# A change to a kernel

A Trainium2 kernel in raw Bass. Each change is traced through the code before it is run; then its result is given, and at the end why.

## The reference

~~~python
import numpy as np
import jax
import jax.numpy as jnp
def _softmax(x, axis=-1):
    return jax.nn.softmax(x, axis=axis)
def _gelu(x):
    return jax.nn.gelu(x, approximate=True)
def _silu(x):
    return jax.nn.silu(x)
def _sigmoid(x):
    return jax.nn.sigmoid(x)
def _layernorm(x, axis=-1, eps=1e-05):
    m = jnp.mean(x, axis=axis, keepdims=True)
    v = jnp.var(x, axis=axis, keepdims=True)
    return (x - m) / jnp.sqrt(v + eps)
def _scatter_add(tgt, idx, src, axis=0):
    return tgt.at[idx].add(src)
def _segment_sum(src, seg, n):
    return jax.ops.segment_sum(src, seg, n)
kernel_name = 'mk_prb_d1_jaxref_r4_553093'
def setup_inputs(seed: int=0):
    np.random.seed(seed)
    _w = jnp.asarray
    def _L0_attn_setup():
        import jax, jax.numpy as jnp
        import numpy as np
        B, N, D_IN, D_OUT, H = (2, 512, 256, 256, 16)
        HEAD_DIM = D_OUT // H
        key = jax.random.key(seed)
        ks = jax.random.split(key, 8)
        s = 0.02
        return {'x': jax.random.normal(ks[0], (B, N, D_IN), dtype=jnp.float32), 'Wq': jax.random.normal(ks[1], (D_IN, D_OUT), dtype=jnp.float32) * s, 'Wk': jax.random.normal(ks[2], (D_IN, D_OUT), dtype=jnp.float32) * s, 'Wv': jax.random.normal(ks[3], (D_IN, D_OUT), dtype=jnp.float32) * s, 'Wo': jax.random.normal(ks[4], (D_OUT, D_OUT), dtype=jnp.float32) * s, 'bo': jnp.zeros((D_OUT,), dtype=jnp.float32), 'w': jax.random.uniform(ks[5], (H,), dtype=jnp.float32), 'v': jax.random.uniform(ks[6], (H,), dtype=jnp.float32)}
    _L0_attn_in = _L0_attn_setup()
    def _L0_ffn_setup():
        import jax, jax.numpy as jnp
        import numpy as np
        E = 8
        TOPK = 2
        SCALE = 2.0
        key = jax.random.key(seed)
        ks = jax.random.split(key, 12)
        B, S, D, F, R = (2, 128, 256, 1024, 16)
        w = lambda k, shp: jax.random.normal(k, shp, dtype=jnp.float32) * 0.02
        return {'hidden_states': jax.random.normal(ks[0], (B, S, D), dtype=jnp.float32), 'gate_w': w(ks[1], (E, D)), 'w_gate': w(ks[2], (F, D)), 'w_up': w(ks[3], (F, D)), 'w_down': w(ks[4], (D, F)), 'A1': w(ks[5], (E, R, D)), 'B1': w(ks[6], (E, F, R)), 'A3': w(ks[7], (E, R, D)), 'B3': w(ks[8], (E, F, R)), 'A2': w(ks[9], (E, R, F)), 'B2': w(ks[10], (E, D, R))}
    _L0_ffn_in = _L0_ffn_setup()
    _d = {'L0_attn_x': _L0_attn_in['x'], 'L0_attn_Wq': _L0_attn_in['Wq'], 'L0_attn_Wk': _L0_attn_in['Wk'], 'L0_attn_Wv': _L0_attn_in['Wv'], 'L0_attn_Wo': _L0_attn_in['Wo'], 'L0_attn_bo': _L0_attn_in['bo'], 'L0_attn_w': _L0_attn_in['w'], 'L0_attn_v': _L0_attn_in['v'], 'L0_ffn_gate_w': _L0_ffn_in['gate_w'], 'L0_ffn_w_gate': _L0_ffn_in['w_gate'], 'L0_ffn_w_up': _L0_ffn_in['w_up'], 'L0_ffn_w_down': _L0_ffn_in['w_down'], 'L0_ffn_A1': _L0_ffn_in['A1'], 'L0_ffn_B1': _L0_ffn_in['B1'], 'L0_ffn_A3': _L0_ffn_in['A3'], 'L0_ffn_B3': _L0_ffn_in['B3'], 'L0_ffn_A2': _L0_ffn_in['A2'], 'L0_ffn_B2': _L0_ffn_in['B2']}
    _x0 = _d['L0_attn_x']
    _d['L0_attn_x'] = jax.random.normal(jax.random.fold_in(jax.random.key(seed), 1), (4, 2048, 256), dtype=_x0.dtype)
    del _x0
    return _d
def reference(L0_attn_x, L0_attn_Wq, L0_attn_Wk, L0_attn_Wv, L0_attn_Wo, L0_attn_bo, L0_attn_w, L0_attn_v, L0_ffn_gate_w, L0_ffn_w_gate, L0_ffn_w_up, L0_ffn_w_down, L0_ffn_A1, L0_ffn_B1, L0_ffn_A3, L0_ffn_B3, L0_ffn_A2, L0_ffn_B2):
    def _L0_attn_ref(x, Wq, Wk, Wv, Wo, bo, w, v):
        import jax, jax.numpy as jnp
        import numpy as np
        B, N, D_IN, D_OUT, H = (2, 512, 256, 256, 16)
        HEAD_DIM = D_OUT // H
        b, n, _ = x.shape
        h = w.shape[0]
        hd = Wq.shape[1] // h
        def proj(W):
            return (x @ W).reshape(b, n, h, hd).transpose(0, 2, 1, 3)
        q, k, val = (proj(Wq), proj(Wk), proj(Wv))
        pos = jnp.arange(n)
        R = jnp.abs(pos[:, None] - pos[None, :]).astype(x.dtype)
        wv = w[:, None, None]
        vv = v[:, None, None]
        R_hat = (1.0 + jnp.exp(vv)) / (1.0 + jnp.exp(vv - wv * R))
        scores = jax.nn.relu(jnp.einsum('bhqd,bhkd->bhqk', q, k)) * R_hat[None]
        causal = jnp.triu(jnp.ones((n, n), dtype=bool), k=1)
        scores = jnp.where(causal[None, None], -jnp.inf, scores)
        attn = jax.nn.softmax(scores / np.sqrt(hd).astype(x.dtype), axis=-1)
        ctx = jnp.einsum('bhqk,bhkd->bhqd', attn, val)
        ctx = ctx.transpose(0, 2, 1, 3).reshape(b, n, h * hd)
        return ctx @ Wo + bo
    def _L0_ffn_ref(hidden_states, gate_w, w_gate, w_up, w_down, A1, B1, A3, B3, A2, B2):
        import jax, jax.numpy as jnp
        import numpy as np
        E = 8
        TOPK = 2
        SCALE = 2.0
        B, S, D = hidden_states.shape
        x = hidden_states.reshape(-1, D)
        N = x.shape[0]
        probs = jax.nn.softmax(x @ gate_w.T, axis=-1)
        vals, idx = jax.lax.top_k(probs, TOPK)
        rw = vals / jnp.sum(vals, axis=-1, keepdims=True)
        weight = jnp.zeros((N, E), x.dtype).at[jnp.arange(N)[:, None], idx].add(rw)
        common_w1 = x @ w_gate.T
        common_w3 = x @ w_up.T
        d1 = jnp.einsum('enr,efr->enf', jnp.einsum('nd,erd->enr', x, A1), B1) * SCALE
        d3 = jnp.einsum('enr,efr->enf', jnp.einsum('nd,erd->enr', x, A3), B3) * SCALE
        act = jax.nn.silu(common_w1[None] + d1) * (common_w3[None] + d3)
        out = jnp.einsum('ne,enf->nf', weight, act) @ w_down.T
        z = jnp.einsum('enf,erf->enr', act, A2)
        out = out + jnp.einsum('ne,enr,edr->nd', weight, z, B2) * SCALE
        return out.reshape(B, S, D)
    x = L0_attn_x
    xn = _layernorm(x, axis=-1)
    x = x + _L0_attn_ref(xn, L0_attn_Wq, L0_attn_Wk, L0_attn_Wv, L0_attn_Wo, L0_attn_bo, L0_attn_w, L0_attn_v) + _L0_ffn_ref(xn, L0_ffn_gate_w, L0_ffn_w_gate, L0_ffn_w_up, L0_ffn_w_down, L0_ffn_A1, L0_ffn_B1, L0_ffn_A3, L0_ffn_B3, L0_ffn_A2, L0_ffn_B2)
    return x
_drawn_inputs = setup_inputs
def setup_inputs(seed=0):
    import zlib
    import numpy as np
    out = dict(_drawn_inputs(seed))
    spreads = {'L0_attn_bo': (0.0, 2.0)}
    factors = {'L0_attn_Wq': 8.0,
     'L0_attn_Wk': 8.0,
     'L0_attn_Wv': 8.0,
     'L0_attn_Wo': 8.0,
     'L0_attn_w': 8.0,
     'L0_attn_v': 8.0,
     'L0_ffn_gate_w': 8.0,
     'L0_ffn_A1': 8.0,
     'L0_ffn_B1': 8.0,
     'L0_ffn_A3': 8.0,
     'L0_ffn_B3': 8.0,
     'L0_ffn_A2': 8.0,
     'L0_ffn_B2': 8.0}
    for name, (base, spread) in spreads.items():
        noise = np.random.default_rng([zlib.crc32(name.encode()), seed]).standard_normal(out[name].shape)
        drawn = base * np.exp(spread * noise) if base else spread * noise
        out[name] = jnp.asarray(drawn.astype(out[name].dtype))
    for name, factor in factors.items():
        out[name] = (out[name] * factor).astype(out[name].dtype)
    return out
~~~

## The kernel

This version passes the check below. Parts that the changes do not touch are left out, as marked.

~~~python
import concourse.bass as bass
from concourse import mybir
from contextlib import ExitStack
F32 = mybir.dt.float32
BF16 = mybir.dt.bfloat16
U32 = mybir.dt.uint32
ALU = mybir.AluOpType
ACT = mybir.ActivationFunctionType
P = 128
B, N, D = 4, 2048, 256
H, HD = 16, 16
F, E, R = 1024, 8, 16
ER = E * R
EPS = 1e-5
LORA_SCALE = 2.0
DT = D // P
FT = F // P
G = 512
GT = G // P
GB = N // G
TT = B * N // P
NP = 3
QK_STORES = 2 * DT * NP
PIECES = ["xT0", "xT1", "v0", "v1", "v2", "v3", "u0", "u1", "q0", "q1", "mask0", "mask1", "weight0", "weight1", "k0", "k1"]
NPC = len(PIECES)
JOBS = [(0, 0)] + [job for f in range(1, FT) for job in ((f, 0), (f - 1, 1))] + [(FT - 1, 1)]
NJ = len(JOBS)
JOB_AT = {job: n for n, job in enumerate(JOBS)}
PIECES_AFTER = {1: (0, 1)} | {n: (n,) for n in range(2, NJ)}
NG1 = B * GB
TABLE = P - 1 + N
ROWS = 8 * HD
class UnitLoads:
    def __init__(self, u, qx, kx, factor, v_ctx, q_parts, k_parts, table, v_dram, qk_in, factor_in, v_in):
        b, h = u // H, u % H
        self.qx, self.kx, self.factor, self.v_ctx = qx, kx, factor, v_ctx
        self.q = q_parts[h, :, :, b * N:(b + 1) * N].rearrange("a d t -> (a d) t")
        self.k = k_parts[h, :, :, b * N:(b + 1) * N]
        self.table_row = bass.AP(tensor=table.tensor, offset=h * TABLE, ap=[[1, P], [1, N]])
        self.v_rows = v_dram[b].rearrange("(t p) d -> p t d", p=P)
        self.qk_in, self.factor_in, self.v_in = qk_in, factor_in, v_in
    def load_qk(self, sp):
        sp.dma_start(self.qx[0:2 * NP * HD, :], self.q.unsqueeze(0).to_broadcast([2, NP * HD, N])).then_inc(self.qk_in, 16)
        sp.dma_start(self.qx[2 * NP * HD:ROWS, :], self.q[0:2 * HD, :]).then_inc(self.qk_in, 16)
        for a, (r0, r1) in enumerate(((0, 3), (3, 6), (6, 8))):
            sp.dma_start(self.kx[r0 * HD:r1 * HD, :], self.k[a:a + 1].to_broadcast([r1 - r0, HD, N])).then_inc(self.qk_in, 16)
    def load_factor(self, sp):
        sp.dma_start(self.factor[:], self.table_row).then_inc(self.factor_in, 16)
    def load_v(self, sp):
        sp.dma_start(self.v_ctx[:], self.v_rows).then_inc(self.v_in, 16)
def ffn_and_projections(nc, x, wq, wk, wv_router, bo, w, v, a13, wg, wu, b1, b3, wd, a2, b2, q_parts, k_parts, v_dram, y_dram, table, ident, early, unit0):
    ctx = ExitStack()
    with ctx:
        def sb(name, shape, dt=F32):
            return ctx.enter_context(nc.sbuf_tensor(name, shape, dt))
        def sem(name):
            return ctx.enter_context(nc.semaphore(name))
# ... lines 58 to 92 left out
        DC = N // P
# ... lines 94 to 97 left out
        ps = ctx.enter_context(nc.psum_tensor("ps", [P, 8, G], F32))
# ... lines 99 to 113 left out
        WEIGHT_LOADS = 7
# ... lines 115 to 117 left out
        def all_groups(engine, prepare, work):
            prepare(0, 0)
            with engine.Fori(0, NG1 // 2 - 1) as pair:
                for i in range(2):
                    work(2 * pair + i, i, True, True)
            work(NG1 - 2, 0, True, False)
            work(NG1 - 1, 1, False, False)
        @block.sync
        def _(sp):
            def load_x(g):
                sp.dma_start(x_sb, x_rows[bass.ds(g, 1)].rearrange("a p t d -> (a p) t d")).then_inc(x_in, 16)
            def store_prepared(g, i):
                for m in range(2 * DT):
                    sp.wait_ge(parts_done, g * (2 * DT) + m + 1)
                    dst = q_parts if m < DT else k_parts
                    heads = slice((m % DT) * H // DT, (m % DT + 1) * H // DT)
                    for a in range(NP):
                        sp.dma_start(dst[heads, a, :, bass.ds(g * G, G)], parts[:, m, a, :]).then_inc(qk_stored, 16)
                sp.wait_ge(piece_out, g * NPC + NPC)
                sp.dma_start(v_rows[bass.ds(g, 1)].rearrange("a p t d -> (a p) t d"), v_sb).then_inc(v_stored, 16)
            def prepare(g, i):
                sp.wait_ge(x_used, 1)
                load_x(1)
                store_prepared(g, i)
            def work(g, i, prepares, loads):
# ... lines 143 to 145 left out
                if prepares:
                    store_prepared(g + 1, 1 - i)
                else:
                    sp.wait_ge(x_used, NG1)
                    sp.wait_ge(piece_psum, (NG1 - 1) * NPC + 2)
# ... lines 151 to 191 left out
            def work(g, i, prepares, loads):
                for n, (f, s) in enumerate(JOBS):
                    pool.wait_ge(act_done, g * NJ + NJ + n - 2)
                    pool.wait_ge(silu_done, g * NJ + n + 1)
                    nc.gpsimd.tensor_tensor(silu_w[:, n % 3, :], silu[:, n % 3, :], weightT[i][:, s, :], ALU.mult).then_inc(silu_w_done, 1)
                    if s == 1 and f >= 1:
                        sum_slots(g, f - 1)
                sum_slots(g, FT - 1)
            def sum_slots(g, f):
                pool.wait_ge(act_done, g * NJ + NJ + JOB_AT[f, 1] + 1)
                pool.wait_ge(y_done, g * 2 + 2)
                nc.gpsimd.tensor_tensor(both[:, f, :], act[:, 0, f, :], act[:, 1, f, :], ALU.add).then_inc(both_done, 1)
            def prepare(g, i):
                pool.wait_ge(table_stored, 32)
            all_groups(pool, prepare, work)
        @block.scalar
        def _(act_e):
# ... lines 209 to 214 left out
            def std_dev(g):
                act_e.wait_ge(stats_done, g + 1)
                nc.scalar.activation(std[:], mean_var[:, :, 1], ACT.Sqrt, bias=eps_col[:]).then_inc(std_done, 1)
            def piece(g, i, k):
                name = PIECES[k]
                what, t = name[:-1], int(name[-1]) if name[-1].isdigit() else 0
                bank = ps[:, 6 + k % 2, :]
                if name == "q0":
# ... lines 223 to 226 left out
                if what in ("q", "k"):
                    m = t + (DT if what == "k" else 0)
                    if m >= 2:
                        act_e.wait_ge(rest_done, g * (2 * DT) + m - 1)
# ... lines 231 to 241 left out
                elif what == "weight":
                    last = copy(weightT[i][:, t, :], bank)
                else:
                    copy(logits[:, t, :], bank[:, D:D + E])
                    last = copy(v_sb[:, t, :], bank[:, 0:D])
                last.then_inc(piece_out, 1)
            def prepare(g, i):
                std_dev(g)
                for k in range(NPC):
                    piece(g, i, k)
            def work(g, i, prepares, loads):
                if prepares:
                    std_dev(g + 1)
                for n, (f, s) in enumerate(JOBS):
                    act_e.wait_ge(silu_w_done, g * NJ + NJ + n - 2)
                    act_e.wait_ge(h_psum, g * NJ + n + 1)
                    nc.scalar.activation(silu[:, n % 3, :], ps[:, 2 * (f % 3), :], ACT.Silu).then_inc(silu_done, 1)
                    for k in PIECES_AFTER.get(n, ()) if prepares else ():
                        piece(g + 1, 1 - i, k)
            all_groups(act_e, prepare, work)
        @block.vector
        def _(dve):
# ... lines 264 to 284 left out
            def decay_factors():
                dve.wait_ge(decay_exp, 2)
                nc.vector.tensor_scalar(factors, factors, 1.0, None, ALU.add).then_inc(decay_step, 1)
                dve.wait_ge(decay_step, 1)
                nc.vector.reciprocal(factors, factors).then_inc(decay_step, 1)
                dve.wait_ge(decay_step, 2)
                nc.vector.scalar_tensor_tensor(out=factors, in0=ev1.unsqueeze(2).to_broadcast([P, H, DC]), scalar=1.0, in1=factors, op0=ALU.add, op1=ALU.mult).then_inc(decay_step, 1)
            def start_y(g, i):
                dve.wait_ge(y_stored, g * 16 + 16)
                nc.vector.tensor_tensor(y_sb[i][:], x_sb, bo_sb[:].unsqueeze(1).to_broadcast([P, GT, D]), ALU.add).then_inc(x_used, 1)
            def split(g, m, out):
                if m == 0:
                    dve.wait_ge(qk_stored, g * (16 * QK_STORES) + 16)
                dve.wait_ge(piece_out, g * NPC + out + 1)
                nc.vector.tensor_copy(parts[:, m, 0, :], qk_f[:, m % 2, :]).then_inc(part1_done, 1)
                dve.wait_ge(part1_done, g * (2 * DT) + m + 1)
                nc.vector.tensor_tensor(rest[:, m % 2, :], qk_f[:, m % 2, :], parts[:, m, 0, :], ALU.subtract).then_inc(rest_done, 1)
                dve.wait_ge(rest_done, g * (2 * DT) + m + 1)
                nc.vector.tensor_copy(parts[:, m, 1, :], rest[:, m % 2, :]).then_inc(part2_done, 1)
                dve.wait_ge(part2_done, g * (2 * DT) + m + 1)
                nc.vector.tensor_tensor(parts[:, m, 2, :], rest[:, m % 2, :], parts[:, m, 1, :], ALU.subtract).then_inc(parts_done, 1)
            def experts(g):
                for t in range(GT):
                    nc.vector.max(top[:, t, :], logits[:, t, :]).then_inc(top_done, 1)
                dve.wait_ge(top_done, g * GT + GT)
                nc.vector.tensor_tensor(dlogit[:], top[:, :, 1], top[:, :, 0], ALU.subtract).then_inc(dl_done, 1)
                for t in range(GT):
                    last = nc.vector.max_index(top_at[:, t, :], top[:, t, :], logits[:, t, :])
                last.then_inc(at_done, 1)
                dve.wait_ge(at_done, g + 1)
                nc.vector.tensor_copy(chosen[:], top_at[:, :, 0:2]).then_inc(chosen_done, 1)
            def masks(g):
                dve.wait_ge(chosen_done, g + 1)
                for s in range(2):
                    for t in range(GT):
                        last = nc.vector.tensor_scalar(mask[:, s, t, :], expert_of[:], chosen[:, t, s:s + 1], None, ALU.is_equal)
                last.then_inc(mask_done, 1)
            def weights(g):
                dve.wait_ge(edl_done, g + 1)
                nc.vector.tensor_scalar(den[:], edl[:], 1.0, None, ALU.add).then_inc(den_done, 1)
                dve.wait_ge(den_done, g + 1)
                nc.vector.reciprocal(rw[:, 0, :], den[:]).then_inc(rw0_done, 1)
                dve.wait_ge(rw0_done, g + 1)
                nc.vector.tensor_tensor(rw[:, 1, :], edl[:], rw[:, 0, :], ALU.mult).then_inc(rw_done, 1)
                dve.wait_ge(rw_done, g + 1)
                nc.vector.tensor_copy(weight[:].rearrange("p s t c -> p (s t) c"),
                                      rw[:].rearrange("p s t -> p (s t)").unsqueeze(2).to_broadcast([P, 2 * GT, P])).then_inc(weight_done, 1)
            def masked(g, i):
                dve.wait_ge(piece_out, g * NPC + PIECES.index("mask1") + 1)
                nc.vector.tensor_tensor(dmask[:], maskT[i][:, 1, :], maskT[i][:, 0, :], ALU.subtract).then_inc(dmask_done, 1)
                for a in range(2):
                    nc.vector.tensor_tensor(loraT[i][:, 0, a, :], uT[:, a, :], maskT[i][:, 0, :], ALU.mult)
                dve.wait_ge(dmask_done, g + 1)
                for a in range(2):
                    last = nc.vector.tensor_tensor(loraT[i][:, 1, a, :], uT[:, a, :], dmask[:], ALU.mult)
                last.then_inc(lora_done, 1)
            EXPERTS_AT = 7
# ... lines 342 to 358 left out
            def work(g, i, prepares, loads):
                if prepares:
                    layer_norm(g + 1, 1 - i)
                for n, (f, s) in enumerate(JOBS):
# ... lines 363 to 365 left out
                    nc.vector.tensor_tensor(act[:, s, f, :], ps[:, 2 * (f % 3) + 1, :], silu_w[:, n % 3, :], ALU.mult).then_inc(act_done, 1)
                    for step in steps.get(n, ()) if prepares else ():
                        step(g + 1, 1 - i)
                for s, z in enumerate((z_a, z_b)):
# ... lines 370 to 379 left out
        def _(pe):
            mm = nc.tensor.matmul
            pe.wait_ge(consts, 3)
            def piece(g, i, k, first=False):
                name = PIECES[k]
                what, t = name[:-1], int(name[-1]) if name[-1].isdigit() else 0
                bank = ps[:, 6 + k % 2, :]
                if k < 2 and not first:
# ... lines 388 to 400 left out
                elif what in ("mask", "weight"):
                    pe.wait_ge(mask_done if what == "mask" else weight_done, g + 1)
                    src = mask if what == "mask" else weight
                    for n in range(GT):
                        last = nc.tensor.transpose(bank[:, n * P:(n + 1) * P], src[:, t, n, :], ident[:])
                else:
                    if first and t == 0:
                        pe.wait_ge(wv_router_in, 16)
# ... lines 409 to 413 left out
            def prepare(g, i):
                for k in range(NPC):
                    piece(g, i, k, first=True)
                pe.wait_ge(weights_in, 16 * WEIGHT_LOADS)
                pe.wait_ge(scaled, 3)
            def work(g, i, prepares, loads):
                pe.wait_ge(lora_done, g + 2)
                for n, (f, s) in enumerate(JOBS):
                    gate, up = ps[:, 2 * (f % 3), :], ps[:, 2 * (f % 3) + 1, :]
                    cols = slice(f * P, (f + 1) * P)
                    if s == 0:
                        if f >= 3:
                            pe.wait_ge(act_done, g * NJ + NJ + JOB_AT[f - 3, 1] + 1)
                        else:
                            pe.wait_ge(act_done, g * NJ + NJ)
                            if f == 2:
                                pe.wait_ge(zm_done, g * 2 + 2)
                        for w, b, out, a in ((wg_sb, b1_sb, gate, 0), (wu_sb, b3_sb, up, 1)):
                            for d in range(DT):
                                mm(out, w[:, d, cols], xnT[i][:, d, :], start=(d == 0), stop=False)
                            last = mm(out, b[:, cols], loraT[i][:, 0, a, :], start=False, stop=True)
                    else:
                        pe.wait_ge(act_done, g * NJ + NJ + JOB_AT[f, 0] + 1)
                        for b, out, a in ((b1_sb, gate, 0), (b3_sb, up, 1)):
                            last = mm(out, b[:, cols], loraT[i][:, 1, a, :], start=False, stop=True, skip_group_check=True)
                    last.then_inc(h_psum, 1)
                    for k in PIECES_AFTER.get(n, ()) if prepares else ():
                        piece(g + 1, 1 - i, k)
                pe.wait_ge(act_done, g * NJ + NJ + JOB_AT[FT - 3, 1] + 1)
                for s in range(2):
                    for f in range(FT):
                        if f >= FT - 2:
                            pe.wait_ge(act_done, g * NJ + NJ + JOB_AT[f, s] + 1)
                        last = mm(ps[:, 4 + s, :], a2_sb[:, f, :], act[:, s, f, :], start=(f == 0), stop=(f == FT - 1))
                    last.then_inc(z_psum, 1)
                if prepares:
                    pe.wait_ge(piece_out, (g + 1) * NPC + NPC)
                pe.wait_ge(both_done, g * FT + FT)
                for n in range(GT):
                    out, tile = ps[:, 6 + n // 2, (n % 2) * D:(n % 2 + 1) * D], slice(n * P, (n + 1) * P)
                    for f in range(FT):
                        mm(out, both[:, f, tile], wd_sb[:, f, :], start=(f == 0), stop=False)
                    if n == 0:
                        pe.wait_ge(z_done, g + 1)
                    last = mm(out, zT[:, tile], b2_sb[:], start=False, stop=True)
                    if n % 2:
                        last.then_inc(y_psum, 1)
            all_groups(pe, prepare, work)
QT = N // P
SLOT = 1024
CHUNK = 512
CB = CHUNK // P // 2
QW = 32
ROWS = 8 * HD
MASKED = -1e30
SM_SCALE = 1.0 / HD ** 0.5
TABLE = P - 1 + N
OG = G // P
QT = N // P
QUAD = 4
NQ = QT // QUAD
SLOT = 1024
CHUNK = QUAD * P
QW = 32
MASKED = -1e30
SM_SCALE = 1.0 / HD ** 0.5
NU = B * H
NTB = 3
NPAIR = 6
HALF = P // 2
NTOP = 32
SLOT_WORK = 75
SECOND_WORK = 126
def attention(nc, q_parts, k_parts, v_dram, y_dram, table, wo, ident, unit0, out):
    ctx = ExitStack()
    with ctx:
        def sb(name, shape, dt=F32):
            return ctx.enter_context(nc.sbuf_tensor(name, shape, dt))
        def sem(name):
            return ctx.enter_context(nc.semaphore(name))
        factor = [unit0.factor, sb("factor1", [P, N])]
        qx = [unit0.qx, sb("qx1", [P, N], BF16)]
        kx = [unit0.kx, sb("kx1", [P, N], BF16)]
        v_ctx = [unit0.v_ctx, sb("v_ctx1", [P, QT, D])]
        vx = [sb(f"vx{i}", [P, QT, QW]) for i in range(2)]
        rows = [sb(f"rows{i}", [P, QUAD, (i + 1) * QUAD * P]) for i in range(NQ)]
        top = sb("row_max", [P, NTOP])
        less_top = sb("less_top", [P, 2, QUAD])
        probs = [sb(f"probs{i}", [P, 2, CHUNK]) for i in range(NPAIR)]
        o_parts = [sb(f"o_parts{i}", [P, NQ, P]) for i in range(2)]
        o_t = [sb(f"o_t{i}", [P, QT, QW]) for i in range(2)]
        inv = sb("inv", [P, 2, QT])
        wo_sb = sb("wo_sb", [P, DT, D])
        ctxT = [sb(f"ctxT{i}", [P, DT, G]) for i in range(2)]
        y = [sb(f"y{i}", [P, GT, D]) for i in range(2)]
        ps = ctx.enter_context(nc.psum_tensor("ps_attn", [P, 8, G], F32))
        ACC = 4 + NTB
        const_step, consts = sem("const_step"), sem("a_consts")
        wo_in = sem("wo_in")
        v_in = [unit0.v_in, sem("v_in1")]
        y_in = [sem(f"y_in{i}") for i in range(2)]
        stored = [sem(f"stored{i}") for i in range(2)]
        qk_in = [unit0.qk_in, sem("qk_in1")]
        factor_in = [unit0.factor_in, sem("factor_in1")]
        vx_done = sem("vx_done")
        s_psum, scaled = sem("s_psum"), sem("s_scaled")
        row_done, diag_done = sem("row_done"), sem("diag_done")
        t_psum, t_read = sem("t_psum"), sem("t_read")
        negated, relu_done, clipped = sem("negated"), sem("relu_done"), sem("clipped")
        pv_done, o_done = sem("pv_done"), sem("o_done")
        inv_done, normed = sem("inv_done"), sem("normed")
        projected = sem("projected")
        NH = NQ // 2
        pairs = [(NQ - 1 - i, i) for i in range(NH)]
        strip = lambda q, r: r if q >= NH else QUAD - 1 - r
        tiles, slots, chunks = [], [], []
        for u in range(NU):
            for half, pair in enumerate(pairs):
                for q in pair:
                    for r in range(QUAD):
                        t = QUAD * q + r
                        first = (t + 2) // 2 * P if (t + 1) * P > SLOT else (t + 1) * P
                        slots += [(len(tiles), 0, first)] + [(len(tiles), first, (t + 1) * P - first)] * (first <= t * P)
                        tiles.append((u, q, r))
                    chunks += [(u, half, [(q, r, k) for r in range(QUAD)]) for k in range(QUAD * q + 1)]
                chunks += [(u, half, [(q, r, QUAD * q + i) for q, i in zip(pair, (i, QUAD - i)) for r in range(i, QUAD)]) for i in range(1, QUAD)]
        NS, NC = len(slots), len(chunks)
        assert all(sorted(strip(q, r) for q, r, k in blocks) == list(range(QUAD)) for u, half, blocks in chunks)
        tile_at = {uqr: n for n, uqr in enumerate(tiles)}
        first_slot = [next(s for s, x in enumerate(slots) if tiles[x[0]][0] == u) for u in range(NU)]
        last_slot = first_slot[1:] + [NS]
        last_slot = [s - 1 for s in last_slot]
        first_chunk = [next(c for c, x in enumerate(chunks) if x[0] == u) for u in range(NU)]
        last_chunk = [c - 1 for c in first_chunk[1:] + [NC]]
        chunk_at = {(u, *block): c for c, (u, half, blocks) in enumerate(chunks) for block in blocks}
        last_of_half = {(u, half): c for c, (u, half, blocks) in enumerate(chunks)}
        ends_tile = lambda s: s + 1 == NS or slots[s + 1][0] != slots[s][0]
        ACT_QUADS = (0,)
        by_act = [n for n, (u, q, r) in enumerate(tiles) if q in ACT_QUADS]
        clipped_at = {n: i + 1 for i, n in enumerate(by_act)}
        row_done_at = {n: i + 1 for i, n in enumerate(n for n in range(len(tiles)) if n not in clipped_at)}
        slot_of = {n: s for s, (n, k0, kn) in enumerate(slots)}
        relu_after, less_after = {}, {}
        for n in by_act:
            u, q, r = tiles[n]
            c = first_chunk[u] + (1, 13)[q] + 2 * r
            relu_after[c] = n
            less_after[c + 2] = n
        pace = [0]
        for s, (n, k0, kn) in enumerate(slots):
            second = SECOND_WORK + (k0 + kn) // 2 if ends_tile(s) and n not in clipped_at else 0
            pace.append(pace[-1] + SLOT_WORK + kn + second)
        def row_free(s):
            n, k0, kn = slots[s]
            u, q, r = tiles[n]
            return max(chunk_at[u - 1, q, r, k] for k in range(k0 // P, (k0 + kn) // P)) if u else -1
        freed = [max([-1] + [row_free(x) for x in range(max(0, s - 8), s)]) for s in range(NS)]
        BATCH, LAG_P, LAG_E, LAG_F = 2, 2, 0, 4
        LEAD = 0.68 * pace[-1] / NU
        batch_after = {c: range(c - LAG_P - BATCH + 1, c - LAG_P + 1) for c in range(BATCH - 1 + LAG_P, NC, BATCH)}
        batch_after[NC - 1] = range(max(max(ks) for ks in batch_after.values()) + 1, NC) if NC - 1 not in batch_after else range(min(batch_after[NC - 1]), NC)
        output_at = {k: c for c, ks in batch_after.items() for k in ks}
        boundary = lambda c: min(x for x in batch_after if x >= min(c, NC - 1))
        evac_after, fold_after, ctx_after, proj_after = {}, {}, {}, {}
        for u in range(NU):
            for half in range(2):
                c = output_at[last_of_half[u, half]]
                evac_after.setdefault(min((c + LAG_E) | 1, NC - 1), []).append((u, half))
            fold_after.setdefault(boundary(c + LAG_F), []).append(u)
        evacs_before = {c: sum(output_at[last_of_half[u, half]] < c for u in range(NU) for half in range(2)) for c in batch_after}
        for b in range(B):
            for g in range(GB):
                c = first_chunk[H * (b + 1) + 3 * g + 2] if b + 1 < B else NC
                for d in range(DT):
                    ctx_after.setdefault(boundary(c + 3 + 8 * d), []).append((b, g, d))
                for half in range(2):
                    proj_after.setdefault(boundary(c + 19 + 8 * half), []).append((b, g, half))
        made, made_at = 0, {}
        def next_slots(c, progress):
            nonlocal made
            first = made
            while made < NS and (pace[made] <= progress * pace[-1] / NC + LEAD or c == NC - 1) and (made < 2 or row_free(made - 2) <= c):
                made += 1
            return range(first, made)
        slots_first, slots_between = next_slots(-1, 0), {}
        outputs = 0
        for c in range(NC):
            for k in batch_after.get(c, ()):
                slots_between[k] = next_slots(c, outputs)
                outputs += 1
            made_at[c] = made
        assert made == NS
        norm_before, add_after = {}, {}
        for c, us in fold_after.items():
            if c < NC - 1:
                norm_before.setdefault(min(made_at[c] + 2, NS), []).extend(us)
        for c, ks in proj_after.items():
            if c < NC - 1:
                add_after.setdefault(made_at[c] - 1, []).extend(ks)
        ring, read_count = [], {}
        for c in range(NC):
            if c % 2:
                ring += [("half", (c // 2, h)) for h in range(2)]
            if c < NC - 1:
                ring += [("fold", u) for u in fold_after.get(c, ())]
                ring += [("ctx", k) for k in ctx_after.get(c, ())]
                ring += [("proj", k) for k in proj_after.get(c, ())]
        ring.append(("fold", NU - 1))
        for g in range(GB):
            ring += [("ctx", (B - 1, g, d)) for d in range(DT)]
            if g:
                ring += [("proj", (B - 1, g - 1, half)) for half in range(2)]
        ring += [("proj", (B - 1, GB - 1, half)) for half in range(2)]
        ring_at = {x: i for i, x in enumerate(ring)}
        counts = {"read": 0, "proj": 0}
        for kind, i in ring:
            what = "proj" if kind == "proj" else "read"
            counts[what] += 1
            read_count[kind, i] = counts[what]
        assert len(ring_at) == len(ring) and read_count["proj", (B - 1, GB - 1, 1)] == B * GB * 2
        def bank_of(kind, i):
            return ps[:, 4 + ring_at[kind, i] % NTB, :]
        def wait_for_bank(pe, kind, i):
            at = ring_at[kind, i] - NTB
            if at >= 0:
                was = ring[at]
                pe.wait_ge(projected if was[0] == "proj" else t_read, read_count[was])
        LOADS = 5
        v_rows = [v_dram[b].rearrange("(t p) d -> p t d", p=P) for b in range(B)]
        y_rows = y_dram.rearrange("b (g t p) d -> b g p t d", p=P, t=GT)
        out_rows = out.rearrange("b (g t p) d -> b g p t d", p=P, t=GT)
        block = ctx.enter_context(nc.Block())
        @block.sync
        def _(sp):
            def unit(u):
                return UnitLoads(u, qx[u % 2], kx[u % 2], factor[u % 2], v_ctx[u // H % 2], q_parts, k_parts, table, v_dram, qk_in[u % 2], factor_in[u % 2], v_in[u // H % 2])
            def load_y(b, g):
                n = b * GB + g
                if n >= 2:
                    sp.wait_ge(stored[n % 2], 16 * (n // 2))
                sp.dma_start(y[n % 2][:], y_rows[b, g]).then_inc(y_in[n % 2], 16)
            def store(b, g):
                n = b * GB + g
                sp.wait_ge(projected, 2 * n + 2)
                sp.dma_start(out_rows[b, g], y[n % 2][:]).then_inc(stored[n % 2], 16)
            unit(1).load_factor(sp)
            unit(1).load_qk(sp)
            sp.dma_start(wo_sb[:], wo.rearrange("(t p) c -> p t c", p=P)).then_inc(wo_in, 16)
            for g in range(2):
                load_y(0, g)
            unit(H).load_v(sp)
            for u in range(2, NU):
                sp.wait_ge(s_psum, last_slot[u - 2] + 1)
                unit(u).load_qk(sp)
                sp.wait_ge(scaled, last_slot[u - 2] + 1)
                unit(u).load_factor(sp)
                b, i = u // H - 1, u % H
                if b >= 0 and i >= 5 and (i - 5) % 3 == 0:
                    g = (i - 5) // 3
                    store(b, g)
                    n = b * GB + g + 2
                    load_y(n // GB, n % GB)
                if b >= 0 and i == 15 and b + 2 < B:
                    sp.wait_ge(t_read, read_count["ctx", (b, GB - 1, DT - 1)])
                    unit((b + 2) * H).load_v(sp)
            for g in range(GB):
                store(B - 1, g)
                if g + 2 < GB:
                    load_y(B - 1, g + 2)
            for i in range(2):
                sp.wait_ge(stored[i], 16 * (B * GB // 2))
        @block.gpsimd
        def _(pool):
            for i in range(2):
                nc.gpsimd.memset(vx[i][:], 0.0).then_inc(const_step, 1)
            pool.wait_ge(const_step, 2)
            for i in range(2):
                nc.gpsimd.memset(vx[i][:, :, HD:HD + 1], 1.0).then_inc(consts, 1)
            pool.wait_ge(consts, 2)
            for n, (u, q, r) in enumerate(tiles):
                b, h, t = u // H, u % H, QUAD * q + r
                if n % QT == 0:
                    if h == 0:
                        pool.wait_ge(v_in[b % 2], 16 * (b // 2 + 1))
                    if u >= 2:
                        pool.wait_ge(pv_done, last_chunk[u - 2] + 1)
                    nc.gpsimd.tensor_copy(vx[u % 2][:, :, 0:HD], v_ctx[b % 2][:, :, h * HD:(h + 1) * HD]).then_inc(vx_done, 1)
                diag = rows[q][:, r, t * P:(t + 1) * P]
                if n in clipped_at:
                    pool.wait_ge(clipped, clipped_at[n])
                else:
                    pool.wait_ge(row_done, row_done_at[n])
                nc.gpsimd.affine_select(out=diag, in_=diag, compare_op=ALU.is_ge, fill=MASKED, base=0,
                                        pattern=[[-1, P]], channel_multiplier=1).then_inc(diag_done, 1)
        @block.scalar
        def _(act_e):
            def read(kind, i, dst, src, func, scale=1.0):
                act_e.wait_ge(t_psum, ring_at[kind, i] + 1)
                nc.scalar.activation(dst, src, func, scale=scale).then_inc(t_read, 1)
            def exponent(j, h):
                if j >= NPAIR:
                    act_e.wait_ge(pv_done, 2 * (j - NPAIR) + 2)
                read("half", (j, h), probs[j % NPAIR][:, h, :], bank_of("half", (j, h)), ACT.Exp, SM_SCALE)
            def negate(n):
                s = slot_of[n]
                act_e.wait_ge(scaled, s + QUAD)
                nc.scalar.activation(less_top[:, (clipped_at[n] - 1) // QUAD % 2, :], top[:, s % NTOP:s % NTOP + QUAD], ACT.Copy, scale=-1.0).then_inc(negated, 1)
            def relu(n):
                u, q, r = tiles[n]
                row = rows[q][:, r, 0:(QUAD * q + r + 1) * P]
                act_e.wait_ge(scaled, slot_of[n] + 1)
                nc.scalar.activation(row, row, ACT.Relu).then_inc(relu_done, 1)
            def less_max(n):
                u, q, r = tiles[n]
                i = clipped_at[n] - 1
                row = rows[q][:, r, 0:(QUAD * q + r + 1) * P]
                act_e.wait_ge(negated, i // QUAD + 1)
                act_e.wait_ge(relu_done, i + 1)
                nc.scalar.activation(row, row, ACT.Identity, bias=less_top[:, i // QUAD % 2, r:r + 1]).then_inc(clipped, 1)
            def accumulated(u, half):
                q1, q0 = pairs[half]
                if u >= 2 and half == 0:
                    act_e.wait_ge(t_psum, ring_at["fold", u - 2] + 1)
                act_e.wait_ge(pv_done, max(batch_after[output_at[last_of_half[u, half]]]) + 1)
                nc.scalar.activation(o_parts[u % 2][:, q0:q1 + 1:q1 - q0, :], ps[:, ACC, :].rearrange("p (q c) -> p q c", c=P)[:, q0:q1 + 1:q1 - q0, :],
                                     ACT.Copy).then_inc(o_done, 1)
            def folded(u):
                if u >= 2:
                    act_e.wait_ge(normed, u - 1)
                act_e.wait_ge(t_psum, ring_at["fold", u] + 1)
                o, bank = o_t[u % 2][:].rearrange("p (q r) c -> p q r c", r=QUAD), bank_of("fold", u).rearrange("p (q r c) -> p q r c", r=QUAD, c=QW)
                nc.scalar.activation(o[:, 0:NH], bank[:, 0:NH, ::-1, :], ACT.Copy)
                nc.scalar.activation(o[:, NH:NQ], bank[:, NH:NQ], ACT.Copy).then_inc(t_read, 1)
            def ctx_in(b, g, d):
                n = b * GB + g
                if n >= 2 and d == 0:
                    act_e.wait_ge(t_psum, ring_at["proj", (n // GB if n % GB >= 2 else b - 1, (n - 2) % GB, 1)] + 1)
                read("ctx", (b, g, d), ctxT[n % 2][:, d, :], bank_of("ctx", (b, g, d)), ACT.Copy)
            for c in range(1, NC, 2):
                for h in range(2):
                    exponent(c // 2, h)
                if c == NC - 1:
                    break
                for u, half in evac_after.get(c, ()):
                    accumulated(u, half)
                if c in less_after:
                    less_max(less_after[c])
                if c in relu_after:
                    n = relu_after[c]
                    if tiles[n][2] == 0:
                        negate(n)
                    relu(n)
                for u in fold_after.get(c, ()):
                    folded(u)
                for k in ctx_after.get(c, ()):
                    ctx_in(*k)
            for u, half in evac_after[NC - 1]:
                accumulated(u, half)
            folded(NU - 1)
            for g in range(GB):
                for d in range(DT):
                    ctx_in(B - 1, g, d)
        @block.vector
        def _(dve):
            def scale(s):
                n, k0, kn = slots[s]
                u, q, r = tiles[n]
                if s == first_slot[u]:
                    dve.wait_ge(factor_in[u % 2], 16 * (u // 2 + 1))
                if row_free(s) > freed[s]:
                    dve.wait_ge(t_psum, ring_at["half", (row_free(s) // 2, 1)] + 1)
                if k0:
                    dve.wait_ge(scaled, s)
                dve.wait_ge(s_psum, s + 1)
                at_k0 = (QUAD * q + r) * P + P - 1 - k0
                f = factor[u % 2]
                f = f[:, at_k0::-1] if at_k0 == kn - 1 else f[:, at_k0:at_k0 - kn:-1]
                nc.vector.tensor_tensor_reduce(out=rows[q][:, r, k0:k0 + kn], in0=ps[:, 2 * (s % 2):2 * (s % 2) + 2, :].rearrange("p a b -> p (a b)")[:, 0:kn],
                                               in1=f, scale=1.0, scalar=top[:, (s - 1) % NTOP:(s - 1) % NTOP + 1] if k0 else 0.0,
                                               op0=ALU.mult, op1=ALU.max, accum_out=top[:, s % NTOP:s % NTOP + 1]).then_inc(scaled, 1)
            def less_max(s):
                n, k0, kn = slots[s]
                u, q, r = tiles[n]
                if n in clipped_at:
                    return
                row = rows[q][:, r, 0:k0 + kn]
                dve.wait_ge(scaled, s + 1)
                nc.vector.tensor_scalar(row, row, 0.0, top[:, s % NTOP:s % NTOP + 1], ALU.max, ALU.subtract).then_inc(row_done, 1)
            def invert(u):
                dve.wait_ge(t_read, read_count["fold", u])
                nc.vector.reciprocal(inv[:, u % 2, :], o_t[u % 2][:, :, HD]).then_inc(inv_done, 1)
            def normalise(u):
                b, h = u // H, u % H
                dve.wait_ge(inv_done, u + 1)
                nc.vector.tensor_tensor(v_ctx[b % 2][:, :, h * HD:(h + 1) * HD], o_t[u % 2][:, :, 0:HD],
                                        inv[:, u % 2, :].unsqueeze(2).to_broadcast([P, QT, HD]), ALU.mult).then_inc(normed, 1)
            def add(b, g, half):
                n = b * GB + g
                if half == 0:
                    dve.wait_ge(y_in[n % 2], 16 * (n // 2 + 1))
                dve.wait_ge(t_psum, ring_at["proj", (b, g, half)] + 1)
                y2 = y[n % 2][:, 2 * half:2 * half + 2, :].rearrange("p t d -> p (t d)")
                nc.vector.tensor_tensor(y2, bank_of("proj", (b, g, half)), y2, ALU.add).then_inc(projected, 1)
            for s in range(NS):
                for u in norm_before.get(s, ()):
                    invert(u)
                scale(s)
                for u in norm_before.get(s, ()):
                    normalise(u)
                if s and ends_tile(s - 1):
                    less_max(s - 1)
                for k in add_after.get(s, ()):
                    add(*k)
            less_max(NS - 1)
            for u in norm_before.get(NS, []) + [NU - 1]:
                invert(u)
                normalise(u)
            for g in range(GB):
                for half in range(2):
                    add(B - 1, g, half)
        @block.tensor
        def _(pe):
            mm = nc.tensor.matmul
            pe.wait_ge(consts, 2)
            def scores(s):
                n, k0, kn = slots[s]
                u, q, r = tiles[n]
                if s == first_slot[u]:
                    pe.wait_ge(qk_in[u % 2], 16 * LOADS * (u // 2 + 1))
                if s >= 2:
                    pe.wait_ge(scaled, s - 1)
                for i, k in enumerate(range(k0, k0 + kn, G)):
                    wd = min(G, k0 + kn - k)
                    for a in range(0, P, QW):
                        at = (QUAD * q + r) * P + a
                        last = mm(ps[a:a + QW, 2 * (s % 2) + i, 0:wd], qx[u % 2][:, at:at + QW], kx[u % 2][:, k:k + wd], start=True, stop=True)
                last.then_inc(s_psum, 1)
            def wait_for_rows(c):
                u, half, blocks = chunks[c]
                for q in sorted({q for q, r, k in blocks}):
                    n = tile_at[u, q, QUAD - 1]
                    if blocks[0][2] == 0 and n in clipped_at:
                        pe.wait_ge(clipped, clipped_at[n])
                    elif blocks[0][2] == 0:
                        pe.wait_ge(row_done, row_done_at[n])
                    if blocks[-1][2] >= QUAD * q:
                        pe.wait_ge(diag_done, n + 1)
            def transposed(j):
                for c in (2 * j, 2 * j + 1):
                    wait_for_rows(c)
                for h in range(2):
                    wait_for_bank(pe, "half", (j, h))
                last = {}
                for c in (2 * j, 2 * j + 1):
                    u, half, blocks = chunks[c]
                    for q, r, k in blocks:
                        at = (QUAD * (c % 2) + strip(q, r)) * HALF
                        for h, own in enumerate((slice(0, HALF), slice(HALF, P))):
                            last[h] = nc.tensor.transpose(bank_of("half", (j, h))[:, at:at + HALF], rows[q][own, r, k * P:(k + 1) * P], ident[own, own])
                        if c % 2 and (q, r, k) == blocks[-1]:
                            last[0].then_inc(t_psum, 1)
                            last[1].then_inc(t_psum, 1)
            def probs_of(c, a):
                at = (QUAD * (c % 2) + a) * HALF
                return probs[c // 2 % NPAIR][:, :, at:at + HALF]
            def output(c):
                u, half, blocks = chunks[c]
                if c == first_chunk[u]:
                    pe.wait_ge(vx_done, u + 1)
                if c == min(batch_after[output_at[c]]) and evacs_before[output_at[c]]:
                    pe.wait_ge(o_done, evacs_before[output_at[c]])
                pe.wait_ge(t_read, read_count["half", (c // 2, 1)])
                for q, r, k in blocks:
                    a = strip(q, r)
                    last = mm(ps[a * QW:(a + 1) * QW, ACC, q * P:(q + 1) * P].rearrange("p (h c) -> p h c", h=2), vx[u % 2][:, k, :], probs_of(c, a),
                              start=(k == 0 and q >= NH), stop=(k == QUAD * q + r), skip_group_check=(q < NH))
                last.then_inc(pv_done, 1)
            def folded(u):
                pe.wait_ge(o_done, 2 * u + 2)
                wait_for_bank(pe, "fold", u)
                for q in range(NQ):
                    last = nc.tensor.transpose(bank_of("fold", u)[:, q * P:(q + 1) * P], o_parts[u % 2][:, q, :], ident[:])
                last.then_inc(t_psum, 1)
            def ctx_transposed(b, g, d):
                pe.wait_ge(normed, H * (b + 1))
                wait_for_bank(pe, "ctx", (b, g, d))
                for i in range(GT):
                    last = nc.tensor.transpose(bank_of("ctx", (b, g, d))[:, i * P:(i + 1) * P], v_ctx[b % 2][:, g * GT + i, d * P:(d + 1) * P], ident[:])
                last.then_inc(t_psum, 1)
            def project(b, g, half):
                n = b * GB + g
                if n == 0:
                    pe.wait_ge(wo_in, 16)
                pe.wait_ge(t_read, read_count["ctx", (b, g, DT - 1)])
                wait_for_bank(pe, "proj", (b, g, half))
                for i in range(2):
                    for d in range(DT):
                        last = mm(bank_of("proj", (b, g, half))[:, i * D:(i + 1) * D], ctxT[n % 2][:, d, (2 * half + i) * P:(2 * half + i + 1) * P], wo_sb[:, d, :],
                                  start=(d == 0), stop=(d == DT - 1))
                last.then_inc(t_psum, 1)
            for s in slots_first:
                scores(s)
            for c in range(NC):
                if c % 2:
                    transposed(c // 2)
                for k in batch_after.get(c, ()):
                    for s in slots_between[k]:
                        scores(s)
                    output(k)
                if c == NC - 1:
                    break
                for u in fold_after.get(c, ()):
                    folded(u)
                for k in ctx_after.get(c, ()):
                    ctx_transposed(*k)
                for k in proj_after.get(c, ()):
                    project(*k)
            folded(NU - 1)
# ... lines 932 to 939 left out
def program(nc, x, wq, wk, wv_router, wo, bo, w, v, a13, wg, wu, b1, b3, wd, a2, b2, out):
    ctx = ExitStack()
    with ctx:
        q_parts = nc.dram_tensor("q_parts", [H, NP, HD, B * N], BF16, kind="Internal").ap()
        k_parts = nc.dram_tensor("k_parts", [H, NP, HD, B * N], BF16, kind="Internal").ap()
        table = nc.dram_tensor("table", [H, TABLE], F32, kind="Internal").ap()
        y_dram = nc.dram_tensor("y_dram", [B, N, D], F32, kind="Internal").ap()
        v_dram = nc.dram_tensor("v_dram", [B, N, D], F32, kind="Internal").ap()
        ident = ctx.enter_context(nc.sbuf_tensor("ident", [P, P], F32))
        early = ctx.enter_context(nc.sbuf_tensor("early", [P, 8 * GT * D], F32))
        qk_in, factor_in, v_in = (ctx.enter_context(nc.semaphore(n)) for n in ("qk_in0", "factor_in0", "v_in0"))
# ... lines 951 to 954 left out
def kernel(**inputs):
# ... lines 956 to 970 left out
    args = {n: nc.dram_tensor(n, t.shape, F32, kind="ExternalInput").ap() for n, t in arrays.items()}
    out = nc.dram_tensor("out", [B, N, D], F32, kind="ExternalOutput").ap()
# ... lines 973 to 975 left out
~~~

## The check

Each version is built for the chip and then run in the instruction-level simulator with its race detector on. The run must end, and the outputs must be finite and agree with the reference within bounds. A version can fail by a data race, a semaphore race, a deadlock, NaN or inf, wrong values, a read of memory that it has not written, or a refusal by the build. The simulator fills memory that was never written with NaN and refuses most reads of bytes that still belong to an earlier tile. The race detector takes semaphore waits and drains, with what follows from them, as order. Queue order serves between TensorE's matmuls and transposes, except in the row-tile case below; on another engine it does not order a compute instruction's write after an earlier compute instruction's read, whatever the distance. It also counts as data races, when nothing orders them, two engines on one PSUM bank and 32-partition quadrant, reads included; two matmuls from different row tiles of one tiling mode into one bank and quadrant; and two Pool instructions in which different Q7 cores both read or both write the same 16 partitions, the cores being counted from each operand's start partition. A wait on an engine's compute instruction covers its earlier compute instructions. Most reads of SBUF or PSUM bytes last written under another tensor's name are refused, padding included.

## Change 1, to the kernel above

~~~diff
--- before.py
+++ after.py
@@ -556,9 +556,9 @@
         relu_after, less_after = {}, {}
         for n in by_act:
             u, q, r = tiles[n]
-            c = first_chunk[u] + (1, 13)[q] + 2 * r
-            relu_after[c] = n
-            less_after[c + 2] = n
+            relu_at, less_at = ((-5, -3, -1, 1), (3, 5, 7, 9)) if q == 0 else ((11, 13, 15, 17), (19, 21, 23, 23))
+            relu_after.setdefault(max(first_chunk[u] + relu_at[r], 1), []).append(n)
+            less_after.setdefault(first_chunk[u] + less_at[r], []).append(n)
         pace = [0]
         for s, (n, k0, kn) in enumerate(slots):
             second = SECOND_WORK + (k0 + kn) // 2 if ends_tile(s) and n not in clipped_at else 0
@@ -715,7 +715,7 @@
                     act_e.wait_ge(pv_done, 2 * (j - NPAIR) + 2)
                 read("half", (j, h), probs[j % NPAIR][:, h, :], bank_of("half", (j, h)), ACT.Exp, SM_SCALE)
             def negate(n):
-                s = slot_of[n]
+                s = slot_of[n] - QUAD + 1
                 act_e.wait_ge(scaled, s + QUAD)
                 nc.scalar.activation(less_top[:, (clipped_at[n] - 1) // QUAD % 2, :], top[:, s % NTOP:s % NTOP + QUAD], ACT.Copy, scale=-1.0).then_inc(negated, 1)
             def relu(n):
@@ -756,13 +756,12 @@
                     break
                 for u, half in evac_after.get(c, ()):
                     accumulated(u, half)
-                if c in less_after:
-                    less_max(less_after[c])
-                if c in relu_after:
-                    n = relu_after[c]
-                    if tiles[n][2] == 0:
+                for n in less_after.get(c, ()):
+                    less_max(n)
+                for n in relu_after.get(c, ()):
+                    relu(n)
+                    if tiles[n][2] == QUAD - 1:
                         negate(n)
-                    relu(n)
                 for u in fold_after.get(c, ()):
                     folded(u)
                 for k in ctx_after.get(c, ()):
~~~

### Trace

1. The diff, hunk by hunk.
 - Hunk 1: `relu_after` and `less_after` become lists. Relu goes to `first_chunk[u]` plus (-5, -3, -1, 1), floored at 1, and the subtract goes to plus (3, 5, 7, 9), for q = 0. Host indices only.
 - Hunk 2: `negate` now gets the r = 3 tile and takes `slot_of[n] - QUAD + 1`. Touches `top`, `less_top`, `scaled`, `negated`.
 - Hunk 3: the ACT loop iterates over the lists, runs `relu` before `negate`, and calls `negate` at r = 3. Touches `rows[0]`, `relu_done`, `clipped`.

2. Numbering. `pairs` is [(3,0),(2,1)]. Slots per unit: q=3 has t=12..15, two slots each, 8. q=0 has 4 single slots (rows of at most 512 columns). q=2 has 8 and q=1 has 4 (t=7 is exactly 1024, single). That is 24 per unit, and the q=0 slots are 24u+8..24u+11. Chunks: 13+1+3 and 9+5+3, so 34 per unit. `first_chunk[u]` = 34u is even, and every offset is odd, so every key is visited by `for c in range(1, NC, 2)`. `ACT_QUADS = (0,)`, so the second tuple pair, with its doubled 23, is never used. For u=0 the floor puts all four relus at c=1, in r order; `setdefault(...).append` keeps all four. No tile is lost.

3. The slice in `negate`. For r=3, `slot_of` = 24u+11, so s = 24u+8. The wait `scaled >= s + QUAD` is 24u+12, which covers all four slots. The old code used r=0 and gave the same s. 24u+8 mod 32 runs through 8, 0, 24, 16, so `s % NTOP + QUAD` never passes 32. `(clipped_at[n] - 1) // QUAD % 2` is u % 2 for r=3 as well (clipped_at = 4u+4). The same four columns reach the same `less_top` half, with nothing out of bounds.

4. Does each subtract follow its max and relu? ACT order for unit u: relu r0 at 34u-5, r1 at 34u-3, r2 at 34u-1, r3 at 34u+1 and then negate; subtracts at 34u+3, +5, +7, +9. `less_max` waits `negated >= u+1` and `relu_done >= i+1`; both increments are earlier on ACT. For u=0: relus and negate at c=1, subtracts from 3. Unit 1's relus start at 29, after 9. Counts stay in tile order. The subtract list runs before the relu list within one c, but no c holds both kinds.

5. Can the earlier relu deadlock? ACT at c=34u-5 blocks on `scaled >= 24u+9`, with exponents only through chunk 34u-5 issued. PE must therefore issue slot 24u+8 without needing a later exponent. `output(k)` needs k's exponent; at PE's c the batch is k=c-3 and c-2, so at c=34u-3 PE needs exponents through 34u-5. `transposed` at 34u-3 needs ring entries three back, which here are halves of 34u-5 or older, or the projection of 34u-7 where there is one. PE thus reaches the end of c=34u-3 at least.

6. When is the slot made? Work per unit: q=3 tiles 276+192(t+1) each sum to 12240. q=0: 4·75+128·10 = 1580 (no `second`, as they are in `clipped_at`). q=2: 9168. q=1: 804+192·26 = 5796. Total 28784; LEAD = 19573; one output is worth 28784/34 = 846.6. Slot 24u+8 starts at 28784u+12240, so it needs progress ≥ 34u-8.66, that is 34u-8. Starts at +9, +10, +11 are 12443, 12774, 13233, giving -8.42, -8.03, -7.49, that is 34u-8, 34u-8, 34u-7. Progress at c runs over c-3 and c-2, so at c=34u-5 it is 34u-8 and then 34u-7. All four slots are made at PE's c=34u-5, while the relu needs them by 34u-3. The other guard, `row_free(made - 2) <= c`: slot 24u+6 frees at 34(u-1)+7, slot 24u+7 at 34(u-1)+16, slots +8 and +9 at chunk 34(u-1)+13, all below 34u-5. For u=0 the limit is 19573 against a last q=0 start of 13233, so `slots_first` holds them.

7. Is DVE able to run those slots before ACT moves on? `scale` waits `t_psum` for chunk 34u-21 or thereabouts, long issued. `invert` of u-1: the last half's output is at 34u+1, fold at `boundary(34u+5)`, and `norm_before` is at `made_at[34u+5] + 2`, beyond 24u+11. The fold of u-2 is at 34u-29, already past on ACT. `add`: the latest projection is at 34(u-1)+27 = 34u-7; limit there is 28784u-9·846.6+19573 = 28784u+11954, between slot +7's start (9991) and +8's (12240), so `add` sits after slot 24u+7, ahead of the relu's slots. Its projection comes from PE's c=34u-7, whose bank and `ctx` waits name ACT reads before 34u-5. `y_in` was loaded some three units earlier by SP. No cycle.

8. The other ACT work at those c. ctx reads fall at 34u'+3 and +11, folds at 34u+5; none shares an offset with the relus. `accumulated(u-1, 1)` is at 34u+1 and runs before relu r3; its `pv_done` needs outputs 34u-2 and 34u-1, whose exponents precede it. `transposed` for chunk 34u+13 waits `clipped` of the r=3 tile, produced at ACT 34u+9. The two transpose steps after 34u+9 need exponents only up to 34u+11, so ACT is not held up by PE, nor PE by ACT.

9. Data order of the rows. `relu` rewrites `rows[0][:, r]` in place after `scaled >= slot_of[n]+1`. The previous unit's readers are PE transposes; `scale` waited on their `t_psum` before writing, and those transposes waited on `clipped` and `diag_done`, so ACT's and Pool's older accesses are covered too. Pool still starts on `clipped`. Moving the relu earlier puts it inside no older reader's window.

10. `top` and `less_top`. Slot 24u+8 of `top` is overwritten by slot 24(u+1)+16, a q=2 slot of unit u+1, which waits (itself or via an earlier slot) on transposes of unit u's second half. PE reached these after waiting on `clipped` for unit u, and `negate` precedes that on ACT. `negate(u)` overwrites what `less_max(u-2)` read: its `scaled` wait follows `scale`, which follows unit u-1's transposes, which follow `clipped`. Ordered by semaphores, not by queue.

11. Values. Relu and the subtraction commute with where the negated maximum is formed; `top` is seeded with 0.0, so it is the maximum after relu. The arithmetic is unchanged, and no new operand kind or allocation appears.

12. Weighing. No step left a fault. Lines 932–939 (left out, end of `attention`) and the omitted parts of the first phase are not touched. The riskiest new access is `relu` at 34u-5, ahead of its own unit; it is closed by `pace[made] <= progress * pace[-1] / NC + LEAD`, which yields those slots at PE's c=34u-5, one pair before the limit. The forecast is a pass.

Verdict before the run: it passes the check (chance of passing: 91 in 100).

### Result

The version passed the check. It also gave the right result on a Trainium2 chip.

## Why change 1 passed

A near version produced NaN or inf:

~~~text
NonfiniteError: dt.float32@ps_attn_set+2048:[[4096, 128], [1, 512]]_acted has 132 nonfinite elements, 0.201416015625%
~~~

From that version to this one:

~~~diff
--- before.py
+++ after.py
@@ -716,5 +716,5 @@
                 read("half", (j, h), probs[j % NPAIR][:, h, :], bank_of("half", (j, h)), ACT.Exp, SM_SCALE)
             def negate(n):
-                s = slot_of[n]
+                s = slot_of[n] - QUAD + 1
                 act_e.wait_ge(scaled, s + QUAD)
                 nc.scalar.activation(less_top[:, (clipped_at[n] - 1) // QUAD % 2, :], top[:, s % NTOP:s % NTOP + QUAD], ACT.Copy, scale=-1.0).then_inc(negated, 1)
~~~

The place most likely to break is which maxima `negate` reads. The rule is the code's own indexing: `less_max` adds `less_top[..., r]` to row r of q = 0, so column r must hold minus that row's maximum.

A unit has 24 slots, and q = 0 takes 24u+8 to 24u+11. The call now sits under `if tiles[n][2] == QUAD - 1:`, so `slot_of[n]` is 24u+11, and `s = slot_of[n] - QUAD + 1` brings s back to 24u+8. `act_e.wait_ge(scaled, s + QUAD)` then waits for 24u+12, all four maxima. `s % NTOP` is 8, 0, 24 or 16, so the slice stays inside `top`.

The near version kept `s = slot_of[n]` and negated slots 24u+11 to 24u+14: r = 3's maximum for row 0, and q = 2 maxima for the rest. It also waited longer, so order was not its fault. A borrowed maximum smaller than a row's own leaves a large positive score for `ACT.Exp`. The message fits: offset 2048 of 4096 is bank 4, one of the `half` banks, and 132 of 65536 results are nonfinite. Overflow there is the likely reading; the message does not name the maximum.

The earlier relus hold because the q = 0 slots are made by PE's c = 34u-5.

The trace in hindsight. Step 3 decided it: 24u+8 again, with `scaled` at 24u+12. Steps 5 to 7 closed the deadlock question with real counts.

One number in step 6 is false: "slots +8 and +9 at chunk 34(u-1)+13". Slot +9 is r = 1 with k = 0 and 1. Block k = 1 of q = 0 belongs to the diagonal chunk with outer i = 3, so it frees at 34(u-1)+16. That is still below 34u-5, so the guard passes and the conclusion stands.

The pass settles the doubts about deadlock and about the reuse of `top` and `less_top` in the simulator; the chip run gave the right result. No step rested on left-out lines.

To carry over. When a call that serves a group moves from the group's first member to its last, recompute every index derived from that member, as well as the wait: here a later base still met its semaphore but picked other rows' maxima.
